# A change to a kernel

A Trainium2 kernel in raw Bass. Each change is traced through the code before it is run; then its result is given, and at the end why.

## The inputs

From the reference program:

~~~python
kernel_name = 'mk_xattn_seq_d2_seqx_r4_9bab84'
~~~

The reference program's inputs, by name, type and shape:

~~~text
x: float32 [8, 256, 256]
ctx_768: float32 [8, 77, 192]
mask_BxS2_if1: int32 [8, 77]
L0_xattn_ln1_g: float32 [4, 256]
L0_xattn_ln1_b: float32 [4, 256]
L0_xattn_w_qkv: float32 [4, 256, 3072]
L0_xattn_w_sa_o: float32 [4, 1024, 256]
L0_xattn_b_sa_o: float32 [4, 256]
L0_xattn_ln2_g: float32 [4, 256]
L0_xattn_ln2_b: float32 [4, 256]
L0_xattn_w_q: float32 [4, 256, 1024]
L0_xattn_w_kv: float32 [4, 192, 2048]
L0_xattn_w_ca_o: float32 [4, 1024, 256]
L0_xattn_b_ca_o: float32 [4, 256]
L0_xattn_ln3_g: float32 [4, 256]
L0_xattn_ln3_b: float32 [4, 256]
L0_xattn_w_ff1: float32 [4, 256, 1024]
L0_xattn_b_ff1: float32 [4, 1024]
L0_xattn_w_ff2: float32 [4, 1024, 256]
L0_xattn_b_ff2: float32 [4, 256]
L1_xattn_Wq: float32 [256, 2048]
L1_xattn_Wk: float32 [192, 2048]
L1_xattn_Wv: float32 [192, 2048]
L1_xattn_Wo: float32 [2048, 256]
L1_xattn_gamma: float32 [256]
L1_xattn_beta: float32 [256]
~~~

## The kernel

This version passes the check below. Parts that the changes do not touch are left out, as marked.

~~~python
from contextlib import ExitStack
import concourse.bass as bass
from concourse import mybir
F32 = mybir.dt.float32
F32R = mybir.dt.float32r
I32 = mybir.dt.int32
ALU = mybir.AluOpType
ACT = mybir.ActivationFunctionType
AX = mybir.AxisListType
P = 128
L = 4
B = 8
S = 256
C = 256
H = 16
D = 64
KC = 77
KP = 78
HF = 8
EPS = 1e-5
SCALE = D ** -0.5
SCALE_F = 256 ** -0.5
NPAIR = H // 2
CH = 1024
NA_LOW, NB, NC, NA_HIGH = 4, 8, 4, 4
PER_LAYER = NA_LOW + NB + NC + NA_HIGH
NSTREAM = NA_HIGH + L * PER_LAYER
NCHUNK = NSTREAM + 12
CW = B * KP
QK_USES = NPAIR * B
LAYER_USES = 2 * QK_USES + B
A_V = {0: (0, 1), 1: (1, 0), 2: (1, 1), 3: (2, None), 5: (3, None), 7: (0, 0)}
A_VNTH = {0: 1, 1: 2, 2: 3, 3: 4, 5: 6, 7: 7}
# ... lines 34 to 42 stand in the diff
LOW_ORDER = [0, 2, 3, 1]
LOW_HI = ({0: (0, 1), 5: (6, 7)}, {})
LOW_HI_END = ({1: (2, 3), 3: (4, 5)}, {0: (2, 3), 2: (4, 5), 4: (6, 7)})
# ... lines 46 to 50 left out
def build(nc, x, ctx_t, mask, wts, par, rows, rows_f, out):
    with ExitStack() as ctx:
        def sb(name, shape, dt=F32):
            return ctx.enter_context(nc.sbuf_tensor(name, shape, dt))
        def sem(name):
            return ctx.enter_context(nc.semaphore(name))
        w0h, w0l = sb("w0h", [P, 8 * CH], F32R), sb("w0l", [P, 8 * CH], F32R)
        w1h, w1l = sb("w1h", [P, 8 * CH], F32R), sb("w1l", [P, 8 * CH], F32R)
        staged = sb("staged", [P, CH])
# ... lines 60 to 62 left out
        hTh, hTl = sb("hTh", [P, 2, S], F32R), sb("hTl", [P, 2, S], F32R)
# ... lines 64 to 66 left out
        qkh, qkl = sb("qkh", [P, 2, 512], F32R), sb("qkl", [P, 2, 512], F32R)
# ... lines 68 to 72 left out
        cTh, cTl = sb("cTh", [P, 2, CW], F32R), sb("cTl", [P, 2, CW], F32R)
        kbk = sb("kbk", [P, 2, 4 * KP], F32R)
# ... lines 75 to 93 left out
        pv = [ctx.enter_context(nc.psum_tensor(f"pv{i}", [P, 512], F32)) for i in range(2)]
        pj = ctx.enter_context(nc.psum_tensor("pj", [P, 512], F32))
        po = ctx.enter_context(nc.psum_tensor("po", [P, 512], F32))
        def f(ap):
            return ap.bitcast(F32)
# ... lines 99 to 104 stand in the diff
        stg_in = sem("stg_in")
        w_hi = sem("w_hi")
        w_lo = sem("w_lo")
# ... lines 108 to 119 left out
        pj_hi = sem("pj_hi")
        pj_free = sem("pj_free")
        v_full = sem("v_full")
        v_hi = sem("v_hi")
        v_free = sem("v_free")
        ctx_in = sem("ctx_in")
        ctx_b = sem("ctx_b")
# ... lines 127 to 134 left out
        a_pv = sem("a_pv")
# ... lines 136 to 141 left out
        b_sc = sem("b_sc")
# ... lines 143 to 191 left out
        GIVEN = 1
# ... lines 193 to 195 left out
        def mm3(pe, o, w, m, start, stop, lint=False):
            (wh, wl), (mh, ml) = w, m
            pe.matmul(o, wh, mh, start=start, stop=False, skip_group_check=lint)
            pe.matmul(o, wh, ml, start=False, stop=False, skip_group_check=lint)
            return pe.matmul(o, wl, mh, start=False, stop=stop, skip_group_check=lint)
        def mm2_rest(pe, o, w, m, stop, rest):
            (wh, wl), (mh, ml) = w, m
            pe.matmul(o, wh, mh, start=False, stop=False)
            if rest == "moving":
                return pe.matmul(o, wl, mh, start=False, stop=stop)
            return pe.matmul(o, wh, ml, start=False, stop=stop)
        def cols(pair, a, b):
            return pair[0][:, a:b], pair[1][:, a:b]
        W0, W1 = (w0h, w0l), (w1h, w1l)
        def following(b, mode):
            return 0 if mode == "last" else b + 1
        class At:
            def __init__(self, eng, l, b, ln_stage):
                keep = (lambda v: v if isinstance(v, int) else eng.snap(v))
                self.b, self.l = b, l
                self.past = l * QK_USES
                self.own = self.past + QK_USES
                self.t = keep(l * B + b)
                self.heads = keep(self.t * H)
                self.pairs = keep(self.t * NPAIR)
                base, each = ((1, NPAIR), (QK_USES + 1, NPAIR), (2 * QK_USES, 1))[ln_stage]
                self.uses = keep(l * LAYER_USES + b * each + base)
                self.lns = keep(l * 24 + b + ln_stage * 8)
                self.biases = keep(l * 24 + 8 * ln_stage + b)
                if ln_stage == 0:
# ... lines 226 to 233 stand in the diff
            if isinstance(b, int):
                return xres[:, b, :, :]
            return xres[:, bass.ds(b, 1), :, :].rearrange("p o q c -> p (o q) c")
        vb = pv[1]
# ... lines 238 to 251 left out
        def ln_apply(dve, b, n):
            dve.wait_ge(ln_rs, n + 1)
            dve.wait_ge(ln_hT, n + GIVEN)
# ... lines 255 to 258 left out
        def ln_turn(pe, use, n, bank=pj, full=pj_full, free=pj_free):
            pe.wait_ge(ln_nm, n + 1)
            pe.wait_ge(free, use - 1 + GIVEN)
            for c in range(2):
                for q in range(2):
                    last = pe.transpose(bank[:, c * S + q * P:c * S + (q + 1) * P],
                                        norm[:, q, c * P:(c + 1) * P], ident[:, :])
            last.then_inc(full, 1)
        def ln_raw(dve, st, use, bank=pj, full=pj_full, hi=pj_hi, free=pj_free):
            dve.wait_ge(full, use)
            gb = pk[:, (st - 1) * 4:st * 4] if st else pn[:, :]
            for c in range(2):
                dve.tensor_scalar(htr[:, c, :], bank[:, c * S:(c + 1) * S], gb[:, c:c + 1],
                                  gb[:, 2 + c:3 + c], ALU.mult, ALU.add).then_inc((hi, free)[c], 1)
        def ln_raw_act(act, st, use):
            act.wait_ge(v_full, use)
            gb = pk[:, (st - 1) * 4:st * 4] if st else pn[:, :]
            for c in range(2):
                act.activation(htr[:, c, :], vb[:, c * S:(c + 1) * S], ACT.Identity, bias=gb[:, 2 + c:3 + c],
                               scale=gb[:, c:c + 1]).then_inc((v_hi, v_free)[c], 1)
        def ln_hi(act, use, free=pj_free):
            act.wait_ge(free, use + GIVEN)
            act.activation(hTh[:, :, :], htr[:, :, :], ACT.Copy).then_inc(ln_hh, 1)
# ... lines 282 to 286 left out
        def split_half(pool, reg, dst, before, i):
            n, half_ = before + i // 2, i % 2
            if half_ == 0:
                pool.wait_ge(stg_in, (n - 2) * 16)
            src = staged[:, half_ * 512:(half_ + 1) * 512]
            if isinstance(dst, int):
                hi, lo = (w[:, dst + half_ * 512:dst + half_ * 512 + 512] for w in reg)
            else:
                hi, lo = (w[:, bass.ds(dst + half_ * 512, 512)] for w in reg)
            pool.tensor_tensor(hi, src, ones[:, :].to_broadcast([P, 512]), ALU.mult).then_inc(w_hi, 1)
            pool.wait_ge(w_hi, n * 2 + half_ + 1)
            last = pool.tensor_tensor(lo, src, f(hi), ALU.subtract)
            if half_:
                last.then_inc(w_lo, 1)
        def split_piece(pool, reg, dst, before, i):
            n, half_ = before + i // 4, i // 2 % 2
            src = staged[:, half_ * 512:(half_ + 1) * 512]
            if isinstance(dst, int):
                hi, lo = (w[:, dst + half_ * 512:dst + half_ * 512 + 512] for w in reg)
            else:
                hi, lo = (w[:, bass.ds(dst + half_ * 512, 512)] for w in reg)
            if i % 2 == 0:
                if half_ == 0:
                    pool.wait_ge(stg_in, (n - 2) * 16)
                pool.tensor_tensor(hi, src, ones[:, :].to_broadcast([P, 512]), ALU.mult).then_inc(w_hi, 1)
                return
# ... lines 313 to 318 stand in the diff
            return staged[:, i % 2 * 512:i % 2 * 512 + 512], cols(W0, at, at + 512)
        def low_hi(act, l, i):
            src, (hi, lo) = low_half(i)
            if i % 2 == 0:
                act.wait_ge(stg_in, (l * PER_LAYER + NA_HIGH + i // 2 - 2) * 16)
            act.activation(hi, src, ACT.Copy).then_inc(w_hi, 1)
        def low_lo(pool, l, i):
            src, (hi, lo) = low_half(i)
            pool.wait_ge(w_hi, (l * PER_LAYER + NA_HIGH) * 2 + i + 1)
            last = pool.tensor_tensor(lo, src, f(hi), ALU.subtract)
            if i % 2:
                last.then_inc(w_lo, 1)
        def a_qk_pe(pe, i, use, ln):
            pe.wait_ge(pj_free, use - 1 + GIVEN)
            pe.wait_ge(ln_hT, ln + GIVEN)
            at = QK_AT[i // 2] + (i % 2) * 512
# ... lines 335 to 368 left out
        def a_v_act(act, v, use):
            hi, lo, src = v_parts(v)
            act.wait_ge(v_full, use)
            act.activation(hi, src, ACT.Copy).then_inc(v_hi, 1)
        def a_v_dve(dve, v, use):
            hi, lo, src = v_parts(v)
            dve.wait_ge(v_hi, use)
            dve.tensor_tensor(lo, src, f(hi), ALU.subtract).then_inc(v_free, 1)
        def a_slot_pe(pe, a, s, mode, b0=None, c1=None):
            new, old = mode != "tail", (lambda k: s - k >= 0 or mode != "first")
            at = lambda k: old(k) and (new or s - k < 0)
# ... lines 380 to 407 left out
            if new:
                pe.wait_ge(pj_free, a.uses + s + GIVEN)
# ... lines 410 to 424 left out
            if new and s == A_LN:
                ln_turn(pe, a.vuses + A_LN_USE, a.lns + 1, vb, v_full, v_free)
            if mode == "last" and s == 7:
# ... lines 428 to 439 stand in the diff
            if at(2):
                p = (s - 2) % NPAIR
                pe.wait_ge(a_ol, a.pairs + (s - 2) + 1)
                if p == 4 and mode == "first":
                    pe.wait_ge(w_lo, a.l * PER_LAYER + NA_HIGH + 4)
# ... lines 445 to 448 left out
                for q in range(2):
                    qs = slice(q * P, (q + 1) * P)
                    w = O_AT + p * 256
                    last = mm3(pe, po[:, q * C:(q + 1) * C], (oth[:, p % 2, qs], otl[:, p % 2, qs]),
                               cols(W0, w, w + 256), p == 0 and q == 0, p == NPAIR - 1, lint=True)
# ... lines 454 to 461 stand in the diff
            new, old = mode != "tail", (lambda k: s - k >= 0 or mode != "first")
            at = lambda k: old(k) and (new or s - k < 0)
            N = lambda k, j: a.heads + (s - k) * 2 + j + 1
            def hi(j):
                act.wait_ge(a_tp, N(1, j))
                if old(2):
                    act.wait_ge(a_pv, N(2, j))
                elif a.l:
                    act.wait_ge(c_f2, a.past)
                act.activation(pth[:, j, :], pt[j][:, :], ACT.Copy).then_inc(a_ph, 1)
            def halves_meet(k, j):
                act.wait_ge(a_pv, N(k, j))
                src, dst = (slice(D, P), slice(0, D)) if j == 0 else (slice(0, D), slice(D, P))
                act.activation(part[dst, :], pv[0][src, j * S:(j + 1) * S], ACT.Copy).then_inc(a_pc, 1)
# ... lines 476 to 499 left out
            if mode == "first":
                for i in LOW_HI[a.l > 0].get(s, ()):
# ... lines 502 to 515 stand in the diff
                exp(1)
            if new and s in A_V and not (s == 7 and mode == "last"):
# ... lines 518 to 526 stand in the diff
                for i in LOW_HI_END[a.l > 0].get(s, ()):
                    low_hi(act, a.l, i)
        def a_slot_dve(dve, a, s, mode, b, b0=None):
            new, old = mode != "tail", (lambda k: s - k >= 0 or mode != "first")
            at = lambda k: old(k) and (new or s - k < 0)
# ... lines 532 to 539 left out
            def lo(j):
                dve.wait_ge(a_ph, N(1, j))
                dve.tensor_tensor(ptl[:, j, :], pt[j][:, :], f(pth[:, j, :]), ALU.subtract).then_inc(a_pl, 1)
            def add(k, j):
                p = (s - k) % NPAIR
                dve.wait_ge(a_pc, N(k, j))
                if j == 0 and old(k + 2):
                    dve.wait_ge(a_ol, a.pairs + (s - k) - 1)
# ... lines 548 to 576 left out
            if new and s == 3:
                ln_apply(dve, following(b, mode), a.lns + 1)
            if at(1):
# ... lines 580 to 594 stand in the diff
            dve.wait_ge(full, count)
            dve.wait_ge(xb, xbs)
# ... lines 597 to 609 left out
        def a_slot_pool(pool, a, s, mode, b, l):
            new, old = mode != "tail", (lambda k: s - k >= 0 or mode != "first")
            at = lambda k: old(k) and (new or s - k < 0)
# ... lines 613 to 618 left out
            if new:
# ... lines 620 to 627 left out
                if s == 5:
                    if mode == "first":
                        pool.wait_ge(par_in, a.l * 32 + 32)
                    pool.wait_ge(ln_nm, a.lns + 1)
# ... lines 632 to 643 left out
            if mode == "first":
                for i in LOW_LO_END[l > 0].get(s, ()):
                    low_lo(pool, l, i)
# ... lines 647 to 687 stand in the diff
            w = BV + i * 512
            mm3(pe, vb[0:KC, 0:256], (ch[:, 0, :], cl[:, 0, :]), cols(W1, w, w + 256), True, False)
            last = mm2_rest(pe, vb[0:KC, 0:256], (ch[:, 1, :], None), cols(W1, w + 256, w + 512), True,
                            "stationary")
            last.then_inc(v_full, 1)
        def b_v_act(act, i, use):
            act.wait_ge(v_full, use)
            act.activation(vhl[0:KC, i % 2, 0, :, 0:D], vb[0:KC, 0:256].rearrange("p (h d) -> p h d", h=4),
                           ACT.Copy).then_inc(v_hi, 1)
        def b_v_dve(dve, i, use):
            dve.wait_ge(v_hi, use)
            dve.tensor_tensor(vhl[0:KC, i % 2, 0, :, D:2 * D],
                              vb[0:KC, 0:256].rearrange("p (h d) -> p h d", h=4),
                              f(vhl[0:KC, i % 2, 0, :, 0:D]), ALU.subtract).then_inc(v_free, 1)
# ... lines 702 to 716 left out
        def b_scores_pe(pe, a, p, mode):
            old = lambda k: p - k >= 0 or mode != "first"
# ... lines 719 to 724 stand in the diff
                pe.wait_ge(a_ex, a.own * 2 - 1 + p)
            for q in range(2):
                qs = slice(q * P, (q + 1) * P)
                last = mm3(pe, sc[m][:, q * 2 * KP:(q + 1) * 2 * KP], (qkh[:, m, qs], qkl[:, m, qs]),
                           (kbk[:, m, 0:2 * KP], kbk[:, m, 2 * KP:4 * KP]), True, True)
            last.then_inc(b_sc, 1)
        def b_out_pe(pe, a, p, mode):
            new, old = mode != "tail", (lambda k: p - k >= 0 or mode != "first")
            N = lambda k: a.pairs + (p - k) + 1
            if old(3) and (new or p - 3 < 0):
# ... lines 735 to 741 stand in the diff
                    pe.wait_ge(a_ot, a.own * 2)
                for j in range(2):
                    v = vhl[0:KC, (pp // 2) % 2, 0, (pp % 2) * 2 + j, :]
# ... lines 745 to 748 left out
        def b_proj_pe(pe, a, p, mode):
            new, old = mode != "tail", (lambda k: p - k >= 0 or mode != "first")
            N = lambda k: a.pairs + (p - k) + 1
            if old(5) and (new or p - 5 < 0):
                pp = (p - 5) % NPAIR
# ... lines 754 to 758 left out
                for q in range(2):
                    qs = slice(q * P, (q + 1) * P)
                    w = BO + pp * 256
                    last = mm3(pe, po[:, q * C:(q + 1) * C], (oth[:, pp % 2, qs], otl[:, pp % 2, qs]),
                               cols(W1, w, w + 256), pp == 0 and q == 0, pp == NPAIR - 1, lint=True)
                last.then_inc(b_op, 1)
        def b_slot_pe(pe, a, p, mode, b):
# ... lines 766 to 778 stand in the diff
            N = lambda k: a.pairs + (p - k) + 1
            m = p % 2
# ... lines 781 to 792 left out
        def b_slot_act(act, a, p, mode):
            new, old = mode != "tail", (lambda k: p - k >= 0 or mode != "first")
            N = lambda k: a.pairs + (p - k) + 1
            if old(2) and (new or p - 2 < 0):
                m = p % 2
                act.wait_ge(b_tp, N(2))
                if old(4):
                    act.wait_ge(b_pv, N(4))
                else:
                    act.wait_ge(a_pv, a.own * 2)
                act.activation(pth[0:KC, m, :], pt[m][0:KC, :], ACT.Copy).then_inc(b_ph, 1)
# ... lines 804 to 812 stand in the diff
                    act.wait_ge(b_ot, a.pairs2 + (p - 4) * 2 + 2)
                for j in range(2):
                    src, dst = (slice(D, P), slice(0, D)) if j == 0 else (slice(0, D), slice(D, P))
                    last = act.activation(part[dst, :], pv[0][src, j * S:(j + 1) * S], ACT.Copy)
                last.then_inc(b_pc, 1)
            if new:
                b_exp_act(act, a, p, mode)
            if new and p % 2 == 0:
                if old(3):
# ... lines 822 to 828 stand in the diff
            dve.reciprocal(rsum[:, n, :], psums[:, n, :]).then_inc(b_rc, 1)
        def b_top_dve(dve, a, p):
            m = p % 2
            dve.wait_ge(b_sc, a.pairs + p + 1)
            dve.tensor_reduce(nmax[:, m, :], sc[m][:, 0:4 * KP].rearrange("p (g k) -> p g k", g=4)[:, :, 0:KC],
                              AX.X, ALU.max, negate=True).then_inc(b_mx, 1)
        def b_slot_dve(dve, a, p, mode, b):
            new, old = mode != "tail", (lambda k: p - k >= 0 or mode != "first")
            N = lambda k: a.pairs + (p - k) + 1
            m = p % 2
# ... lines 839 to 845 stand in the diff
                dve.wait_ge(b_ph, N(2))
                dve.tensor_tensor(ptl[0:KC, m, :], pt[m][0:KC, :], f(pth[0:KC, m, :]), ALU.subtract)\
                    .then_inc(b_pl, 1)
# ... lines 849 to 855 stand in the diff
                n = (p - 3) % 2
                dve.wait_ge(b_pc, N(3))
                if old(5):
                    dve.wait_ge(b_ol, N(5))
                else:
                    dve.wait_ge(a_ol, a.own - 4 + p)
                for j in range(2):
                    r = slice(D * j, D * j + D)
                    dve.tensor_tensor(otr[r, n, :], pv[0][r, j * S:(j + 1) * S], part[r, :], ALU.add)\
                        .then_inc(b_ot, 1)
            if new:
                if p == 1:
                    ln_stats(dve, following(b, mode), a.lns + 1)
# ... lines 869 to 875 stand in the diff
                last = dve.tensor_copy(dst, f(src[:, :, b * KP:(b + 1) * KP]) if isinstance(b, int)
                                       else f(src[:, :, bass.ds(b * KP, KP)]))
            last.then_inc(ctx_b, 1)
        def b_slot_pool(pool, a, p, mode, b, l):
            new, old = mode != "tail", (lambda k: p - k >= 0 or mode != "first")
            N = lambda k: a.pairs + (p - k) + 1
            if old(1) and (new or p - 1 < 0):
                n = (p - 1) % 2
                pool.wait_ge(b_rc, N(1))
                v = prob[:, n, 0:4 * KC].rearrange("p (g k) -> p g k", g=4)
                pool.tensor_tensor(v, v, rsum[:, n, :].unsqueeze(2).to_broadcast([P, 4, KC]), ALU.mult)\
                    .then_inc(b_nm, 1)
            if old(4) and (new or p - 4 < 0):
                if old(6):
                    pool.wait_ge(b_op, N(6))
                else:
# ... lines 892 to 899 stand in the diff
                pool.wait_ge(ln_nm, a.lns + 1)
                add_bias(pool, b, 1)
# ... lines 902 to 905 left out
        def c_slot_pe(pe, a, m, mode, b0=None):
# ... lines 907 to 926 left out
            if new:
                pe.wait_ge(ln_hT, a.lns + 1 + GIVEN)
# ... lines 929 to 943 left out
            if b0:
                b_proj_pe(pe, b0, m, "tail")
# ... lines 946 to 951 stand in the diff
                ln_hi(act, a.uses + 1)
            if m >= 4 or mode != "first":
                act.wait_ge(c_gw, N(4))
            else:
# ... lines 956 to 961 stand in the diff
            N = lambda k: a.pairs + (m - k) + 1
            dve.wait_ge(c_gl, N(0))
# ... lines 964 to 977 left out
        def c_slot_dve(dve, a, m, mode, b):
            if m == 3 and mode != "first":
                residual(dve, c_f2, a.pairs, c_xr, b - 1, a.biases, pv[0])
            if mode != "tail":
                if m == 7:
                    ln_lo(dve, a.lns + 1)
                c_copy_dve(dve, a, m, mode)
                c_norm_dve(dve, a, m, mode, b)
        def c_rest_pool(pool, a, m):
            N = lambda k: a.pairs + (m - k) + 1
            pool.wait_ge(c_gh, N(0))
            pool.tensor_tensor(g_lo[m % 4], g_raw[m % 4], f(g_hi[m % 4]), ALU.subtract).then_inc(c_gw, 1)
        def c_slot_pool(pool, a, m, mode, b):
            if m == 2:
                ln_rstd(pool, a.lns + 1)
            c_rest_pool(pool, a, m)
# ... lines 994 to 1005 stand in the diff
                return At(eng, l, b, stage)
            a = at(0)
            for i in range(begin, 8):
                slot(a, i, "first", 0)
            with eng.Fori(1, B - 1) as b:
                a = at(b)
                for i in range(8):
                    slot(a, i, "steady", b)
            a = at(B - 1)
            for i in range(8):
                slot(a, i, "last", B - 1)
# ... lines 1017 to 1060 left out
        def product_dst(u):
            base = 4096 * (u // 8) + (u % 8) * 512
# ... lines 1063 to 1312 left out
        def final_pool(pool):
            def slot(t, b4, k, mode):
# ... lines 1315 to 1326 left out
        def _(sp):
            sp.sem_inc(out_done, 16)
            xin = x.rearrange("b (q p) c -> p b q c", p=P)
            sp.dma_start(xres[:, 0:1, :, :], xin[:, 0:1, :, :]).then_inc(x_in, 16)
            sp.dma_start(staged[:, :], wts[0, :, :]).then_inc(stg_in, 16)
            sp.dma_start(landed[:, 4 * CH:5 * CH], wts[1, :, :]).then_inc(first_in[0], 16)
            for e, raw in enumerate((ctx_raw0, ctx_raw1)):
                sp.dma_start(raw, ctx_t[e, :, :]).then_inc(ctx_in, 16)
            sp.dma_start(landed[:, 5 * CH:6 * CH], wts[2, :, :]).then_inc(first_in[1], 16)
            sp.dma_start(landed[:, 3 * CH:4 * CH], wts[3, :, :]).then_inc(first_in[2], 16)
            sp.dma_start(xres[:, 1:2, :, :], xin[:, 1:2, :, :]).then_inc(x_next, 16)
# ... lines 1338 to 1347 stand in the diff
            pe.wait_ge(setup_g, 2)
            ln_turn(pe, 1, 0, vb, v_full, v_free)
            pe.wait_ge(w_lo, 1)
            a_qk_pe(pe, 0, 1, 1)
            pe.wait_ge(w_lo, 2)
            a_v_pe(pe, A_V[7], 2, 1)
            for l in range(L):
                need = {2: 1, 3: 2, 5: 3}
                def a_slot(a, s, mode, b):
                    if mode == "first" and s == 1 and l == 0:
                        pe.wait_ge(w_lo, 3)
                    if mode == "first" and s in need:
                        pe.wait_ge(w_lo, l * PER_LAYER + NA_HIGH + need[s])
                    a_slot_pe(pe, a, s, mode, None, At(pe, l - 1, B, 2) if l and s == 0 and mode == "first" else None)
                batches(pe, 0, l, a_slot)
                a, b0 = At(pe, l, B, 0), At(pe, l, 0, 1)
# ... lines 1364 to 1375 stand in the diff
                    a_qk_pe(pe, 0, a.uses + 1, a.lns + 1)
                c_slot_pe(pe, a, 1, "tail")
                if l + 1 < L:
                    a_v_pe(pe, A_V[7], a.vuses, a.lns + 1)
                else:
# ... lines 1381 to 1384 left out
        def _(act):
# ... lines 1386 to 1395 left out
            for k in (1, 2, 3):
                act.wait_ge(first_in[k - 1], 16)
                if k == 1:
                    act.wait_ge(w_hi, 2)
                act.activation(first_dst(k)[0], landing[(None, 6, 7, 0)[k]], ACT.Copy).then_inc(w_hi, 2)
# ... lines 1401 to 1403 left out
            act.activation(cTh[64:P, 1, :], f(cTl[64:P, 1, :]), ACT.Copy).then_inc(setup_g, 1)
            for l in range(L):
# ... lines 1406 to 1408 left out
                params(l)
                batches(act, 0, l, lambda a, s, mode, b: a_slot_act(act, a, s, mode))
# ... lines 1411 to 1422 stand in the diff
                    a_qk_act(act, 0, a.uses + 1)
                    a_v_act(act, A_V[7], a.vuses)
# ... lines 1425 to 1427 left out
        def _(dve):
            dve.sem_inc(pj_free, GIVEN)
            dve.sem_inc(v_free, GIVEN)
            dve.sem_inc(ln_hT, GIVEN)
# ... lines 1432 to 1434 left out
            dve.memset(f(kbk[:, :, :]), 0.0).then_inc(setup_v, 1)
# ... lines 1436 to 1438 left out
            dve.wait_ge(stg_in, 16)
            hi, lo = first_dst(0)
            dve.tensor_copy(hi, staged[:, :]).then_inc(w_hi, 2)
            ln_apply(dve, 0, 0)
            dve.wait_ge(w_hi, 2)
            dve.tensor_tensor(lo, staged[:, :], f(hi), ALU.subtract).then_inc(w_lo, 1)
# ... lines 1445 to 1447 left out
            dve.wait_ge(w_hi, 4)
            dve.tensor_tensor(first_dst(1)[1], landing[6], f(first_dst(1)[0]), ALU.subtract).then_inc(w_lo, 1)
            a_qk_dve(dve, 0, 1)
            for l in range(L):
                batches(dve, 0, l, lambda a, s, mode, b: a_slot_dve(dve, a, s, mode, b))
                a, b0 = At(dve, l, B, 0), At(dve, l, 0, 1)
                a_slot_dve(dve, a, 0, "tail", B, b0)
# ... lines 1455 to 1461 stand in the diff
                    for i in ((), (0,), (1, 2))[m]:
                        c_copy_dve(dve, c0, i, "first")
                    c_norm_dve(dve, c0, m, "first", 0)
# ... lines 1465 to 1471 stand in the diff
                else:
                    c_slot_dve(dve, a, 3, "tail", B)
# ... lines 1474 to 1476 left out
        def _(pool):
# ... lines 1478 to 1490 left out
            pool.wait_ge(w_lo, 2)
            for k in (2, 3):
                pool.wait_ge(w_hi, 2 * k + 2)
                hi, lo = first_dst(k)
                pool.tensor_tensor(lo, landing[(None, 6, 7, 0)[k]], f(hi), ALU.subtract).then_inc(w_lo, 1)
            for l in range(L):
# ... lines 1497 to 1503 stand in the diff
                    for i in ((), (0,), (1, 2), (3,))[m]:
# ... lines 1505 to 1511 stand in the diff
    import numpy as np
    def tiles(w, n):
# ... lines 1514 to 1583 left out
~~~

## The check

Each version is built for the chip and then run in the instruction-level simulator with its race detector on. The run must end, and the outputs must be finite and agree with the reference within bounds. A version can fail by a data race, a semaphore race, a deadlock, NaN or inf, wrong values, a read of memory that it has not written, or a refusal by the build. The simulator fills memory that was never written with NaN and refuses most reads of bytes that still belong to an earlier tile.

## Change 1, to the kernel above

~~~diff
--- before.py
+++ after.py
@@ -34,9 +34,24 @@
 A_LN, A_LN_USE = 4, 5
 A_V_DONE = [1, 3, 4, 6]
 A_VUSES = 7
-B_VUSES = 5
-B_V_OF = [1, 2, 3, 5]
-LAYER_VUSES = (A_VUSES + B_VUSES) * B
+K_NEAR = 3
+K_REST = {(0, 1): 2, (0, 3): 3, (0, 7): 1, (1, 1): 4, (1, 3): 5, (1, 7): 6, (2, 1): 7}
+def b_bank_uses():
+    n, of = 2, {("k", 0): 1}
+    for b in range(B):
+        for p in range(NPAIR):
+            if p % 2 == 0:
+                of["v", b, p // 2] = n
+                n += 1
+            if (b, p) in K_REST:
+                of["k", K_REST[b, p]] = n
+                n += 1
+            if p == 5:
+                of["ln", b] = n
+                n += 1
+    return of, n - 1
+B_USE_OF, B_VUSES = b_bank_uses()
+LAYER_VUSES = A_VUSES * B + B_VUSES
 O_AT = 0
 QK_AT = [4 * CH, 6 * CH, 7 * CH, 3 * CH]
 V_AT = [5 * CH, 5 * CH + 512, 2 * CH, 2 * CH + 512]
@@ -99,6 +114,10 @@
         x_in = sem("x_in")
         par_in = sem("par_in")
         pn_in = sem("pn_in")
+        k_hi = sem("k_hi")
+        k_near = sem("k_near")
+        k_rest = sem("k_rest")
+        k_in = [[sem(f"k_in{m}{j}") for j in range(2)] for m in range(2)]
         x_next = sem("x_next")
         x_rest = sem("x_rest")
         first_in = [sem(f"first_in{i}") for i in range(3)]
@@ -226,8 +245,7 @@
                     self.vuses = keep(l * LAYER_VUSES + b * A_VUSES + 2)
                 if ln_stage == 1:
                     self.pairs2 = keep(self.t * H)
-                    self.vuses = keep(l * LAYER_VUSES + A_VUSES * B + b * B_VUSES + 1)
-                    self.contexts = keep(l * B + b)
+                    self.vuses = l * LAYER_VUSES + A_VUSES * B + 1
                 if ln_stage == 2:
                     self.vuses = keep(l * LAYER_VUSES + LAYER_VUSES + 2)
         def xs(b):
@@ -313,6 +331,20 @@
             pool.wait_ge(w_hi, n * 2 + half_ + 1)
             last = pool.tensor_tensor(lo, src, f(hi), ALU.subtract)
             if half_:
+                last.then_inc(w_lo, 1)
+        def high_half(i):
+            at = 4 * CH + i * 512
+            return staged[:, i % 2 * 512:i % 2 * 512 + 512], cols(W0, at, at + 512)
+        def high_hi(act, l, i):
+            src, (hi, lo) = high_half(i)
+            if i % 2 == 0:
+                act.wait_ge(stg_in, (l * PER_LAYER + PER_LAYER + i // 2 - 2) * 16)
+            act.activation(hi, src, ACT.Copy).then_inc(w_hi, 1)
+        def high_lo(pool, l, i):
+            src, (hi, lo) = high_half(i)
+            pool.wait_ge(w_hi, (l * PER_LAYER + PER_LAYER) * 2 + i + 1)
+            last = pool.tensor_tensor(lo, src, f(hi), ALU.subtract)
+            if i % 2:
                 last.then_inc(w_lo, 1)
         def low_half(i):
             at = LOW_ORDER[i // 2] * CH + i % 2 * 512
@@ -428,12 +460,12 @@
                 pe.wait_ge(w_lo, a.l * PER_LAYER + NA_HIGH + NA_LOW + NB)
                 if a.l == 0:
                     pe.wait_ge(setup_g, 5)
-                b_qk_pe(pe, 0, a.uses + NPAIR, a.lns + 2, 0)
+                b_qk_pe(pe, 0, a.uses + NPAIR, a.lns + 2, True)
             elif new:
                 a_qk_pe(pe, (s + 1) % NPAIR, a.uses + s + 1, a.lns + (2 if s == 7 else 1))
             if b0:
                 b_scores_pe(pe, b0, 0, "first")
-                b_qk_pe(pe, 1, b0.uses + 1, b0.lns + 1, 0)
+                b_qk_pe(pe, 1, b0.uses + 1, b0.lns + 1, True)
             if at(1):
                 turn(1)
                 out_of(1, 0)
@@ -454,8 +486,10 @@
                 last.then_inc(a_op, 1)
             if new and s in A_V and not (s == 7 and mode == "last"):
                 a_v_pe(pe, A_V[s], a.vuses + A_VNTH[s], a.lns + (2 if s == 7 else 1))
+            if mode == "last" and s == 7:
+                k_rest_pe(pe, 0, a.vuses + A_VNTH[7])
             if b0:
-                b_v_pe(pe, 0, b0.vuses + B_V_OF[0], 0)
+                b_v_pe(pe, 0, b0.vuses + B_USE_OF["v", 0, 0], 0)
             if at(1):
                 out_of(1, 1)
         def a_slot_act(act, a, s, mode, b0=None):
@@ -502,14 +536,14 @@
                     low_hi(act, a.l, i)
             if mode == "last" and s == 7:
                 act.wait_ge(a_sc, a.heads + 2 * s)
-                b_qk_act(act, 0, a.uses + NPAIR)
+                b_qk_act(act, 0, a.uses + NPAIR, True)
             elif new:
                 if old(1):
                     act.wait_ge(a_sc, a.heads + 2 * s)
                 a_qk_act(act, (s + 1) % NPAIR, a.uses + s + 1)
             if b0:
                 act.wait_ge(a_sc, a.heads)
-                b_qk_act(act, 1, b0.uses + 1)
+                b_qk_act(act, 1, b0.uses + 1, True)
             if new and s == 6:
                 ln_hi(act, a.vuses + A_LN_USE, v_free)
             if new:
@@ -518,9 +552,12 @@
                 if old(2):
                     act.wait_ge(a_pv, N(2, 1))
                 a_v_act(act, A_V[s], a.vuses + A_VNTH[s])
+            if mode == "last" and s == 7:
+                act.wait_ge(a_pv, N(2, 1))
+                k_rest_act(act, 0, a.vuses + A_VNTH[7])
             if b0:
                 act.wait_ge(a_pv, a.heads - 4)
-                b_v_act(act, 0, b0.vuses + B_V_OF[0])
+                b_v_act(act, 0, b0.vuses + B_USE_OF["v", 0, 0])
             if at(1):
                 halves_meet(1, 1)
             if mode == "first":
@@ -580,15 +617,17 @@
                 lo(1)
                 add(1, 0)
             if mode == "last" and s == 7:
-                b_qk_dve(dve, 0, a.uses + NPAIR)
+                b_qk_dve(dve, a.l, 0, a.uses + NPAIR, True)
             elif new:
                 a_qk_dve(dve, (s + 1) % NPAIR, a.uses + s + 1)
             if b0:
-                b_qk_dve(dve, 1, b0.uses + 1)
+                b_qk_dve(dve, b0.l, 1, b0.uses + 1, True)
             if new:
                 inverse(1)
             if new and s in A_V and not (s == 7 and mode == "last"):
                 a_v_dve(dve, A_V[s], a.vuses + A_VNTH[s])
+            if mode == "last" and s == 7:
+                k_rest_dve(dve, 0, a.vuses + A_VNTH[7])
             if at(1):
                 add(1, 1)
         def residual(dve, full, count, done, b, xbs, bank=po):
@@ -647,41 +686,63 @@
                 for i in A_PIECES_FIRST_END.get(s, ()):
                     split_piece(pool, W1, b * CH, l * PER_LAYER + b + NA_HIGH + NA_LOW, i)
         BQ, BK, BV, BO = 0, 2 * CH, 4 * CH, 6 * CH
-        def ctxs(t, e, b, n):
-            if isinstance(b, int):
-                return t[:, e, b * KP:b * KP + n]
-            return t[:, e, bass.ds(b * KP, n)]
+        KN = K_NEAR * KP
+        def k_store(p):
+            reg, at = ((w0h, 4 * CH + p * 2 * CW) if p < 3 else (w0l, 4 * CH + (p - 3) * 2 * CW) if p < 6
+                       else ((w1h, w1l)[p - 6], BK))
+            return reg[:, at:at + 2 * CW].rearrange("p (t n) -> p t n", t=2)
         cbh = qkh[:, :, S:S + KP]
         cbl = qkl[:, :, S:S + KP]
-        def b_qk_pe(pe, i, use, ln, ctx_b):
+        def k_product(pe, o, p, a, b):
+            w = BK + p * 256
+            mm3(pe, o, cols(W1, w, w + P), (cTh[:, 0, a:b], cTl[:, 0, a:b]), True, False)
+            return mm2_rest(pe, o, cols(W1, w + P, w + 2 * P), (cTh[:, 1, a:b], None), True, "moving")
+        def b_qk_pe(pe, i, use, ln, near):
             pe.wait_ge(pj_free, use - 1 + GIVEN)
             pe.wait_ge(ln_hT, ln + GIVEN)
+            if near:
+                k_product(pe, pj[:, S:S + KN], i, 0, KN)
             for c in range(2):
                 w = BQ + i * 256 + c * P
-                mm3(pe, pj[:, 0:S], cols(W1, w, w + P), (hTh[:, c, :], hTl[:, c, :]), c == 0, c == 1)
-            w = BK + i * 256
-            mm3(pe, pj[:, S:S + KP], cols(W1, w, w + P),
-                (ctxs(cTh, 0, ctx_b, KP), ctxs(cTl, 0, ctx_b, KP)), True, False)
-            last = mm2_rest(pe, pj[:, S:S + KP], cols(W1, w + P, w + 2 * P), (ctxs(cTh, 1, ctx_b, KP), None),
-                            True, "moving")
+                last = mm3(pe, pj[:, 0:S], cols(W1, w, w + P), (hTh[:, c, :], hTl[:, c, :]), c == 0, c == 1)
             last.then_inc(pj_full, 1)
-        def b_qk_act(act, i, use):
+        def b_qk_act(act, i, use, near):
             act.wait_ge(pj_full, use)
+            if near:
+                act.activation(k_store(i)[:, 0, 0:KN], pj[:, S:S + KN], ACT.Copy).then_inc(k_hi, 1)
+            act.activation(qkh[:, i % 2, 0:S], pj[:, 0:S], ACT.Copy, scale=SCALE).then_inc(pj_hi, 1)
+        def b_qk_dve(dve, l, i, use, near):
+            if near:
+                dve.wait_ge(k_hi, l * NPAIR + i + 1)
+                dve.tensor_tensor(k_store(i)[:, 1, 0:KN], pj[:, S:S + KN], f(k_store(i)[:, 0, 0:KN]),
+                                  ALU.subtract).then_inc(k_near, 1)
+            dve.wait_ge(pj_hi, use)
             m = i % 2
-            act.activation(qkh[:, m, 0:S], pj[:, 0:S], ACT.Copy, scale=SCALE)
+            dve.scalar_tensor_tensor(qkl[:, m, 0:S], pj[:, 0:S], SCALE, f(qkh[:, m, 0:S]), ALU.mult, ALU.subtract)\
+                .then_inc(pj_free, 1)
+        def k_rest_pe(pe, i, use):
+            pe.wait_ge(v_free, use - 1 + GIVEN)
+            k_product(pe, vb[:, 0:CW - KN], i, KN, CW).then_inc(v_full, 1)
+        def k_rest_act(act, i, use):
+            act.wait_ge(v_full, use)
+            act.activation(k_store(i)[:, 0, KN:CW], vb[:, 0:CW - KN], ACT.Copy).then_inc(v_hi, 1)
+        def k_rest_dve(dve, i, use):
+            dve.wait_ge(v_hi, use)
+            dve.tensor_tensor(k_store(i)[:, 1, KN:CW], vb[:, 0:CW - KN], f(k_store(i)[:, 0, KN:CW]),
+                              ALU.subtract)
+            dve.sem_inc(k_rest, 1)
+        def k_fetch(sp, l, b, p):
+            n, m = (l * B + b) * NPAIR + p, p % 2
+            if b == 0:
+                sp.wait_ge(k_near, l * NPAIR + p + 1)
+            if b == K_NEAR and p == 0:
+                sp.wait_ge(k_rest, (l + 1) * NPAIR)
+            if n >= 2:
+                sp.wait_ge(b_sc, n - 1)
             for j in range(2):
                 r = slice(D * j, D * j + D)
-                last = act.activation(kbk[r, m, j * KP:(j + 1) * KP], pj[r, S:S + KP], ACT.Copy)
-            last.then_inc(pj_hi, 1)
-        def b_qk_dve(dve, i, use):
-            dve.wait_ge(pj_hi, use)
-            m = i % 2
-            dve.scalar_tensor_tensor(qkl[:, m, 0:S], pj[:, 0:S], SCALE, f(qkh[:, m, 0:S]), ALU.mult, ALU.subtract)
-            for j in range(2):
-                r = slice(D * j, D * j + D)
-                last = dve.tensor_tensor(kbk[r, m, 2 * KP + j * KP:2 * KP + (j + 1) * KP],
-                                         pj[r, S:S + KP], f(kbk[r, m, j * KP:(j + 1) * KP]), ALU.subtract)
-            last.then_inc(pj_free, 1)
+                sp.dma_start(f(kbk[r, m, :]).rearrange("p (t n) -> p t n", t=2)[:, :, j * KP:(j + 1) * KP],
+                             f(k_store(p)[r, :, b * KP:(b + 1) * KP])).then_inc(k_in[m][j], 16)
         def b_v_pe(pe, i, use, b):
             ch, cl = (t[:, :, b * KP:b * KP + KC] for t in (cTh, cTl))
             pe.wait_ge(v_free, use - 1 + GIVEN)
@@ -719,6 +780,8 @@
             N = lambda k: a.pairs + (p - k) + 1
             m = p % 2
             pe.wait_ge(pj_free, a.uses + p + GIVEN)
+            for j in range(2):
+                pe.wait_ge(k_in[m][j], 16 * ((a.pairs + p) // 2 + 1))
             if old(2):
                 pe.wait_ge(b_ex, N(2))
             else:
@@ -735,7 +798,7 @@
                 pp = (p - 3) % NPAIR
                 m = pp % 2
                 pe.wait_ge(b_pl, N(3))
-                pe.wait_ge(v_free, a.vuses + B_V_OF[pp // 2] - (B_VUSES if p < 3 else 0) + GIVEN)
+                pe.wait_ge(v_free, a.vuses + B_USE_OF["v", a.b - (p < 3), pp // 2] + GIVEN)
                 if old(4):
                     pe.wait_ge(b_ot, a.pairs2 + (p - 4) * 2 + 2)
                 else:
@@ -766,13 +829,16 @@
             b_turn_pe(pe, a, p, mode)
             nxt = p == 7
             if not (nxt and mode == "last"):
-                b_qk_pe(pe, (p + 1) % NPAIR, a.uses + p + 1, a.lns + (2 if nxt else 1), b + 1 if nxt else b)
+                b_qk_pe(pe, (p + 1) % NPAIR, a.uses + p + 1, a.lns + (2 if nxt else 1), b == 0 and not nxt)
             b_scores_pe(pe, a, p, mode)
             b_out_pe(pe, a, p, mode)
             if p % 2 == 0:
-                b_v_pe(pe, p // 2, a.vuses + B_V_OF[p // 2], b)
+                b_v_pe(pe, p // 2, a.vuses + B_USE_OF["v", b, p // 2], b)
+            if (b, p) in K_REST:
+                k = K_REST[b, p]
+                k_rest_pe(pe, k, a.vuses + B_USE_OF["k", k])
             if p == 5:
-                ln_turn(pe, a.vuses + 4, a.lns + 1, vb, v_full, v_free)
+                ln_turn(pe, a.vuses + B_USE_OF["ln", b], a.lns + 1, vb, v_full, v_free)
             b_proj_pe(pe, a, p, mode)
         def b_exp_act(act, a, p, mode):
             old = lambda k: p - k >= 0 or mode != "first"
@@ -804,9 +870,9 @@
             if new:
                 if not (p == 7 and mode == "last"):
                     act.wait_ge(b_sc, a.pairs + p)
-                    b_qk_act(act, (p + 1) % NPAIR, a.uses + p + 1)
+                    b_qk_act(act, (p + 1) % NPAIR, a.uses + p + 1, a.b == 0 and p < 7)
                 if p == 6:
-                    ln_hi(act, a.vuses + 4, v_free)
+                    ln_hi(act, a.vuses + B_USE_OF["ln", a.b], v_free)
             if old(3) and (new or p - 3 < 0):
                 act.wait_ge(b_pv, N(3))
                 if old(4):
@@ -822,7 +888,10 @@
                     act.wait_ge(b_pv, N(3))
                 else:
                     act.wait_ge(a_pv, a.own * 2)
-                b_v_act(act, p // 2, a.vuses + B_V_OF[p // 2])
+                b_v_act(act, p // 2, a.vuses + B_USE_OF["v", a.b, p // 2])
+            if new and (a.b, p) in K_REST:
+                k = K_REST[a.b, p]
+                k_rest_act(act, k, a.vuses + B_USE_OF["k", k])
         def b_inverse_dve(dve, a, p):
             n = p % 2
             dve.wait_ge(b_ex, a.pairs + p + 1)
@@ -839,7 +908,11 @@
             if old(1) and (new or p - 1 < 0) and not (mode == "first" and p == 1):
                 b_inverse_dve(dve, a, p - 1)
             if new and p % 2 == 1:
-                b_v_dve(dve, p // 2, a.vuses + B_V_OF[p // 2])
+                b_v_dve(dve, p // 2, a.vuses + B_USE_OF["v", b, p // 2])
+            before = (b, p - 1) if p else (b - 1, 7)
+            if new and before in K_REST:
+                k = K_REST[before]
+                k_rest_dve(dve, k, a.vuses + B_USE_OF["k", k])
             if p == 5 and mode != "first":
                 residual(dve, b_op, a.pairs, b_xr, b - 1, a.biases)
             if old(2) and (new or p - 2 < 0):
@@ -849,7 +922,7 @@
             if new:
                 b_top_dve(dve, a, p)
                 if not (p == 7 and mode == "last"):
-                    b_qk_dve(dve, (p + 1) % NPAIR, a.uses + p + 1)
+                    b_qk_dve(dve, a.l, (p + 1) % NPAIR, a.uses + p + 1, b == 0 and p < 7)
                 if p == 6:
                     ln_lo(dve, a.lns + 1)
             if old(3) and (new or p - 3 < 0):
@@ -869,7 +942,7 @@
                 if p == 3:
                     ln_apply(dve, following(b, mode), a.lns + 1)
                 if p == 5:
-                    ln_raw(dve, 2 if mode == "last" else 1, a.vuses + 4, vb, v_full, v_hi, v_free)
+                    ln_raw(dve, 2 if mode == "last" else 1, a.vuses + B_USE_OF["ln", b], vb, v_full, v_hi, v_free)
         def context_to_fixed(dve, b, free, value):
             dve.wait_ge(free, value)
             for src, dst in ((cTh, cbh), (cTl, cbl)):
@@ -892,8 +965,8 @@
                     pool.wait_ge(a_op, a.own - 5 + p)
                 pair_hi(pool, b_ot, a.pairs2 + (p - 4) * 2 + 2, b_oh, p % 2)
                 pair_lo(pool, b_oh, b_ol, N(4), p % 2)
-            if new and p in (1, 4):
-                split_half(pool, W0, b * CH, l * PER_LAYER + b + NA_HIGH + NA_LOW + NB, p // 4)
+            if new and p == 1:
+                split_half(pool, W0, b // 2 * CH, l * PER_LAYER + b // 2 + NA_HIGH + NA_LOW + NB, b % 2)
             if new and p == 2:
                 ln_rstd(pool, a.lns + 1)
             if new and p == 5:
@@ -946,6 +1019,7 @@
             if new and m == 4:
                 ln_turn(pe, a.uses + 1, a.lns + 1)
         def c_slot_act(act, a, m, mode):
+            new = mode != "tail"
             N = lambda k: a.pairs + (m - k) + 1
             act.wait_ge(c_f1, N(0))
             if m == 7:
@@ -956,6 +1030,8 @@
                 act.wait_ge(b_tp, a.own - 1 + m // 2)
             act.activation(g_raw[m % 4], f1[m % 4][:, 0:S], ACT.Gelu, bias=pk[:, 8 + m:9 + m])\
                 .then_inc(c_gl, 1)
+            if new and m == (6 if mode == "first" else 1):
+                high_hi(act, a.l, a.b)
             if mode == "last" and a.l + 1 < L and m in (5, 6):
                 low_hi(act, a.l + 1, m - 5)
         def c_copy_dve(dve, a, m, mode):
@@ -994,12 +1070,14 @@
             if m == 5:
                 pool.wait_ge(ln_nm, a.lns + 1)
                 add_bias(pool, b, 2)
+            if m == (6 if mode == "first" else 1):
+                high_lo(pool, a.l, b)
             if mode == "last" and a.l + 1 < L and m >= 6:
                 low_lo(pool, a.l + 1, m - 6)
-        def b_batches(eng, l, slot, begin):
+        def b_batches(eng, stage, l, slot, begin):
             for b in range(B):
-                a = At(eng, l, b, 1)
-                for p in range(0 if b else begin, NPAIR):
+                a = At(eng, l, b, stage)
+                for p in range(0 if b else begin, 8):
                     slot(a, p, "first" if b == 0 else "last" if b == B - 1 else "steady", b)
         def batches(eng, stage, l, slot, begin=0):
             def at(b):
@@ -1338,10 +1416,22 @@
             sp.wait_ge(w_lo, 1)
             sp.dma_start(staged[:, :], wts[NA_HIGH, :, :]).then_inc(stg_in, 16)
             sp.dma_start(xres[:, 2:B, :, :], xin[:, 2:B, :, :]).then_inc(x_rest, 16)
-            with sp.Fori(NA_HIGH + 1, NSTREAM) as k:
-                sp.wait_ge(w_lo, k)
-                sp.dma_start(staged[:, :], wts[bass.ds(k, 1), :, :].rearrange("o p n -> p (o n)"))\
-                    .then_inc(stg_in, 16)
+            def stage(a, b):
+                with sp.Fori(a, b) as k:
+                    sp.wait_ge(w_lo, k)
+                    sp.dma_start(staged[:, :], wts[bass.ds(k, 1), :, :].rearrange("o p n -> p (o n)"))\
+                        .then_inc(stg_in, 16)
+            for l in range(L):
+                base = l * PER_LAYER + NA_HIGH
+                stage(base + 1, base + 13)
+                for b in range(B):
+                    for p in range(NPAIR):
+                        k_fetch(sp, l, b, p)
+                        if b % 2 and p == 6:
+                            k = base + 13 + b // 2
+                            sp.wait_ge(w_lo, k)
+                            sp.dma_start(staged[:, :], wts[k, :, :]).then_inc(stg_in, 16)
+                stage(base + 17, min(base + 21, NSTREAM))
             final_sync(sp)
         @block.tensor
         def _(pe):
@@ -1364,12 +1454,12 @@
                 a_slot_pe(pe, a, 0, "tail", b0)
                 b_slot_pe(pe, b0, 1, "first", 0)
                 a_slot_pe(pe, a, 1, "tail")
-                b_batches(pe, l, lambda a, p, mode, b: b_slot_pe(pe, a, p, mode, b), 2)
+                b_batches(pe, 1, l, lambda a, p, mode, b: b_slot_pe(pe, a, p, mode, b), 2)
                 a, c0 = At(pe, l, B, 1), At(pe, l, 0, 2)
                 pe.wait_ge(w_lo, (l + 1) * PER_LAYER + NA_HIGH)
                 for m in range(5):
                     c_slot_pe(pe, c0, m, "first", a)
-                batches(pe, 2, l, lambda a, m, mode, b: c_slot_pe(pe, a, m, mode), 5)
+                b_batches(pe, 2, l, lambda a, m, mode, b: c_slot_pe(pe, a, m, mode), 5)
                 a = At(pe, l, B, 2)
                 c_slot_pe(pe, a, 0, "tail")
                 if l + 1 < L:
@@ -1411,12 +1501,12 @@
                 act.dma_start(pn[:, :], par[l + 1, :, 0:4]).then_inc(pn_in, 16)
                 a, b0 = At(act, l, B, 0), At(act, l, 0, 1)
                 a_slot_act(act, a, 0, "tail", b0)
-                b_batches(act, l, lambda a, p, mode, b: b_slot_act(act, a, p, mode), 1)
+                b_batches(act, 1, l, lambda a, p, mode, b: b_slot_act(act, a, p, mode), 1)
                 a, c0 = At(act, l, B, 1), At(act, l, 0, 2)
                 for m in range(3):
                     b_slot_act(act, a, m, "tail")
                     c_slot_act(act, c0, m, "first")
-                batches(act, 2, l, lambda a, m, mode, b: c_slot_act(act, a, m, mode), 3)
+                b_batches(act, 2, l, lambda a, m, mode, b: c_slot_act(act, a, m, mode), 3)
                 act.activation(warm[:, :], eps[:, :], ACT.Exp)
                 if l + 1 < L:
                     a = At(act, l, B, 2)
@@ -1455,7 +1545,7 @@
                 for p in (1, 2):
                     b_slot_dve(dve, b0, p, "first", 0)
                 a_slot_dve(dve, a, 2, "tail", B)
-                b_batches(dve, l, lambda a, p, mode, b: b_slot_dve(dve, a, p, mode, b), 3)
+                b_batches(dve, 1, l, lambda a, p, mode, b: b_slot_dve(dve, a, p, mode, b), 3)
                 a, c0 = At(dve, l, B, 1), At(dve, l, 0, 2)
                 for m in range(3):
                     b_slot_dve(dve, a, m, "tail", B)
@@ -1465,7 +1555,7 @@
                 for m in (3, 4):
                     c_slot_dve(dve, c0, m, "first", 0)
                 b_slot_dve(dve, a, 5, "tail", B)
-                batches(dve, 2, l, lambda a, m, mode, b: c_slot_dve(dve, a, m, mode, b), 5)
+                b_batches(dve, 2, l, lambda a, m, mode, b: c_slot_dve(dve, a, m, mode, b), 5)
                 a = At(dve, l, B, 2)
                 if l + 1 < L:
                     a_qk_dve(dve, 0, a.uses + 1)
@@ -1497,7 +1587,7 @@
                 batches(pool, 0, l, lambda a, s, mode, b: a_slot_pool(pool, a, s, mode, b, l))
                 a, b0 = At(pool, l, B, 0), At(pool, l, 0, 1)
                 a_slot_pool(pool, a, 0, "tail", B, l)
-                b_batches(pool, l, lambda a, p, mode, b: b_slot_pool(pool, a, p, mode, b, l), 0)
+                b_batches(pool, 1, l, lambda a, p, mode, b: b_slot_pool(pool, a, p, mode, b, l), 0)
                 a, c0 = At(pool, l, B, 1), At(pool, l, 0, 2)
                 for m in range(4):
                     b_slot_pool(pool, a, m, "tail", B, l)
@@ -1505,7 +1595,7 @@
                         c_rest_pool(pool, c0, i)
                     if m == 2:
                         ln_rstd(pool, c0.lns + 1)
-                batches(pool, 2, l, lambda a, m, mode, b: c_slot_pool(pool, a, m, mode, b), 4)
+                b_batches(pool, 2, l, lambda a, m, mode, b: c_slot_pool(pool, a, m, mode, b), 4)
             barrier(pool, 1)
             final_pool(pool)
 def _chunks(v):
~~~

### Trace

1. Hunks in order.
- Constants: `K_REST`, `b_bank_uses`, `B_USE_OF` and `B_VUSES` replace the fixed five B uses of `vb` per batch. `LAYER_VUSES` follows.
- Semaphores: `k_hi`, `k_near`, `k_rest` and four `k_in`.
- `At`: in stage 1, `vuses` no longer depends on b.
- `high_half`, `high_hi`, `high_lo`: W0 columns 4·CH to 8·CH, with `staged`, `w_hi`, `w_lo`.
- A slots: a near K product in `pj`, and `k_rest_*` for pair 0 in `vb` at the last slot 7.
- B helpers: `k_store` in W0 upper and W1, the new `b_qk_*`, `k_rest_*`, and `k_fetch` DMAs into `kbk`.
- B slots: waits on `k_in`, renumbered uses of `vb`, and K_REST calls.
- B pool: one `split_half` per batch instead of two.
- C slots: `high_hi` and `high_lo`, one half-chunk per batch.
- `b_batches` takes a stage and also unrolls C. The sync stream is cut into staged loops with `k_fetch` between.

2. Bank numbering. `b_bank_uses` starts with ("k",0)=1. For b=0: v0=2, k2=3, v1=4, k3=5, v2=6, ln=7, v3=8, k1=9. For b=1: v0=10, k4=11, v1=12, k5=13, v2=14, ln=15, v3=16, k6=17. For b=2: v0=18, k7=19, v1=20, v2=21, ln=22, v3=23. Batches 3 to 7 take five each, 24 to 48. The final n−1 is 48 = 1 + 7 + 40. The next layer's A `vuses` is then l·LAYER_VUSES+2, with each layer's uses contiguous. On DVE the order for b=0 is v0 at p=1, k2 at p=2, v1 at p=3, k3 at p=4, v2 and then ln at p=5, v3 at p=7, and k1 at the next p=0. That is the PE order, so the numbering itself is consistent.

3. Does every numbered use of `vb` release the bank? A use waits `pe.wait_ge(v_free, use - 1 + GIVEN)`, with GIVEN = 1, so each must add one to `v_free`. `a_v_dve` and `b_v_dve` end in `.then_inc(v_free, 1)`. `ln_raw` and `ln_raw_act` add it on their second half. `k_rest_dve` reads:
`dve.tensor_tensor(k_store(i)[:, 1, KN:CW], vb[:, 0:CW - KN], ..., ALU.subtract)`, then `dve.sem_inc(k_rest, 1)`.
Neither touches `v_free`. `k_rest_act` increments `v_hi`, and `k_rest_pe` increments `v_full`. So no engine returns a K-rest use to `v_free`.

4. Numbers for layer 0. LN is use 1 and the opening V is use 2. A batch 0 has `vuses`=2 and takes uses 3 to 9. Batch 7 has `vuses`=51; its slots 0, 1, 2, 3, LN and 5 are 52 to 57. At slot 7 of the last batch, `k_rest_pe(pe, 0, a.vuses + A_VNTH[7])` is use 58 and waits for v_free ≥ 58. GIVEN plus 57 releases is 58, so it runs. ACT and DVE follow with `v_full` and `v_hi` at 58, and `v_free` stays at 58.

5. The next use is in the A tail slot 0: `b_v_pe(pe, 0, b0.vuses + B_USE_OF["v", 0, 0], 0)`. Here `b0.vuses` is 7·8+1 = 57, so the use is 59. The wait is v_free ≥ 59, but the value is 58. Could another increment arrive? The next on DVE is `b_v_dve` for use 59, which waits v_hi ≥ 59, from `b_v_act`, which waits v_full ≥ 59, from this same stuck PE instruction. The layer's LN uses of `vb` also need PE transposes. PE therefore stops for ever on every schedule.

6. `sem_inc(k_rest, 1)` is a separate instruction, not attached to the subtraction. The Trainium skill's PSUM page says an increment on a trailing sequencer instruction is not a completion signal for the engine work before it. `k_fetch` at b=3 waits `k_rest`, but that wait alone would not order its DMA of `k_store(...)[:, 1, KN:]` behind the last subtraction. That lies far beyond step 5.

7. Does the weight stream balance? At the head of B in layer 0, `w_lo` is 4+4+8 = 16. The pool now runs `split_half(... b // 2 ..., b % 2)` once per batch at p=1. Eight halves make four chunks, so `w_lo` reaches 20 when B ends. The unchanged line ahead of C is `pe.wait_ge(w_lo, (l + 1) * PER_LAYER + NA_HIGH)`, which asks for 24. Chunks 20 to 23 now come from `high_lo` in C, behind `high_hi`, which follows `act.wait_ge(c_f1, N(0))`, which needs PE's C slots. PE would not enter C either: a second cycle, independent of the first.

8. Sync stream: `stage(base + 1, base + 13)` sends chunks 5 to 16. Then 17, 18, 19 and 20 go after b = 1, 3, 5, 7 at p=6, and `stage(21, 25)` is cut to NSTREAM for the last layer. Chunk 17 waits w_lo ≥ 17, reached once batch 1 finishes chunk 16. The staging order closes.

9. Storage: each `k_store` takes 2·624 = 1248 columns. Three from 4096 end at 7840, below 8192, in w0h, and three in w0l. Pairs 6 and 7 use w1h and w1l from 2048 to 3296. Does the first store overwrite live A weights? ACT writes `k_store(0)` after `pj_full` of slot 7. The skill's TensorE page says matmuls complete in program order, so the earlier reads of 4·CH and 5·CH are done. This closes for pair 0.

10. Product shapes: `pj[:, S:S + KN]` covers columns 256 to 490, and `vb[:, 0:390]` fits 512. The K group finishes before the Q group's start in `pj`, so clearing bits costs nothing.

11. In `b_qk_dve` DVE reads `pj[:, S:S+KN]` after `k_hi`, while ACT's second activation may still read `pj[:, 0:S]`. The PSUM page treats two engines reading one bank and quadrant as a collision. This is possible before the stop, but it depends on timing and on whether the simulator flags reads at disjoint columns. Nothing printed shows that it does.

12. Weighing: the missing release on `v_free` stops PE at use 59 of layer 0 on every schedule. The 24-against-20 wait on `w_lo` would stop it again later. The bank read overlap in step 11 is earlier but uncertain, and the unordered `k_rest` is not reached. The forecast is a hang, with PE waiting for v_free ≥ 59 in the A tail.

Verdict before the run: it deadlocks (chance of passing: 2 in 100).

### Result

The version failed with a data race.

~~~text
PsumBankConflict: PSUM bank conflict (core 0): DVE READ(pj) and the earlier Activation READ(pj) both use PSUM bank 6, partitions 0-31, and nothing orders them: the earlier instruction is Activation instruction #724 and engine DVE is only synchronized with Activation instructions through #723.
Prior Instruction I-25027 : ACT Activation out=[dt.float32r@qkh_set:[[1024, 128], [1, 256]]] in=[dt.float32@pj_set:[[512, 128], [1, 256]], 0, 0.125, 0] func=ActivationFunctionType.Copy  update:S[pj_hi]++1
Current Instruction I-33688 : DVE TensorTensor wait:S[k_hi]>=1 out=[dt.float32r@w0h_set+4720:[[8192, 128], [1, 234]]] in=[dt.float32@pj_set+256:[[512, 128], [1, 234]], dt.float32@w0h_set+4096:[[8192, 128], [1, 234]]] op=AluOpType.subtract  update:S[k_near]++1
~~~

## Trying a fix

Step 11: DVE #I-33688 is the `k_near` subtraction, released by `k_hi` alone after Activation #723; Activation #724, I-25027, still reads `pj` columns 0 to 255 in bank 6. Waiting for its `pj_hi` orders the readers. Steps 5 and 7 name stops behind it, and step 6 an increment that is not a completion signal.

~~~diff
--- before.py
+++ after.py
@@ -715,4 +715,5 @@
             if near:
                 dve.wait_ge(k_hi, l * NPAIR + i + 1)
+                dve.wait_ge(pj_hi, use)
                 dve.tensor_tensor(k_store(i)[:, 1, 0:KN], pj[:, S:S + KN], f(k_store(i)[:, 0, 0:KN]),
                                   ALU.subtract).then_inc(k_near, 1)
@@ -730,5 +731,6 @@
             dve.wait_ge(v_hi, use)
             dve.tensor_tensor(k_store(i)[:, 1, KN:CW], vb[:, 0:CW - KN], f(k_store(i)[:, 0, KN:CW]),
-                              ALU.subtract)
+                              ALU.subtract).then_inc(v_free, 1)
+            dve.wait_ge(v_free, use + GIVEN)
             dve.sem_inc(k_rest, 1)
         def k_fetch(sp, l, b, p):
@@ -1457,5 +1459,5 @@
                 b_batches(pe, 1, l, lambda a, p, mode, b: b_slot_pe(pe, a, p, mode, b), 2)
                 a, c0 = At(pe, l, B, 1), At(pe, l, 0, 2)
-                pe.wait_ge(w_lo, (l + 1) * PER_LAYER + NA_HIGH)
+                pe.wait_ge(w_lo, (l + 1) * PER_LAYER)
                 for m in range(5):
                     c_slot_pe(pe, c0, m, "first", a)
@@ -1463,4 +1465,5 @@
                 a = At(pe, l, B, 2)
                 c_slot_pe(pe, a, 0, "tail")
+                pe.wait_ge(w_lo, (l + 1) * PER_LAYER + NA_HIGH)
                 if l + 1 < L:
                     a_qk_pe(pe, 0, a.uses + 1, a.lns + 1)
~~~

`pj_hi` follows both ACT reads. Use 58 now lifts `v_free` to 59, and `k_rest` follows that completion. C enters at `w_lo` 20; PE waits for 24 only after its first tail slot, before A's upper weights, which `high_lo` finishes without PE's tail. No new cycle shows on recount. The remaining risk is in the `kbk` DMAs, the unrolled C slots and left-out lines, which no run has yet reached. Chance of passing: 62 in 100.

The patched version passed the check.

The run confirms the set of four edits, not each one alone; the patched version was not run on a chip. It cures the fault: `pj_hi` orders the near subtraction behind both ACT reads, giving up only their unsafe overlap. The `k_hi` wait is left redundant. `k_rest` now follows a completed subtraction. Whether the last layer needs the 24-chunk wait's counterpart, `w_lo` ≥ 84, rests on left-out lines.

## Why change 1 failed

The Trainium skill's PSUM page decides it: two engines in one bank and 32-partition quadrant need an order, even for reads of disjoint columns. Before the change, `dve.wait_ge(pj_hi, use)` stood before every `pj` read in `b_qk_dve`, and the increment sat on ACT's last read. On a chip, overlapping reads raise `PSUM_COLLISION` and mostly return wrong data, so it is harmful there too (not run).

The trace in hindsight. Step 11 reached the exact pair, then discounted it: "depends on timing and on whether the simulator flags reads at disjoint columns. Nothing printed shows that it does." The check faults the pair for want of an order, so no timing is needed. Step 12 therefore ranked a certain, earlier fault below a later one: in A slot 7, `b_qk_dve` comes before `k_rest_dve`.

The hang of steps 3 to 5 recounts correctly but lies later, and no run showed it. The patched version closes it with `.then_inc(v_free, 1)` on the subtraction.

Step 7's wait, 24 against 20, also stands by the code. The patched version asks for `(l + 1) * PER_LAYER` before C, which is 20 in layer 0, and puts the wait for 24 after PE's first C tail slot.

Step 6's `sem_inc(k_rest, 1)` remains a separate instruction, but `dve.wait_ge(v_free, use + GIVEN)` now stands before it. Step 9 closed only pair 0's store and left the others untraced.

To carry over. When one engine's several accesses to a PSUM bank get separate semaphores, check that each of them is ordered, before or after, against every access by another engine to the same bank and quadrant. A wait for the first increment does not order the later accesses. Disjoint columns and read-only access give no protection within a bank and quadrant.
